# Two-layer selective scan, layer norm and top-two mixture-of-experts feed-forward block

A Trainium2 kernel in raw Bass, and a series of changes to it. Each change is traced through the code, then its result is given.

The kernel loads four batches of 512 tokens and runs a two-layer gated scan, whose second layer takes its inputs through the composed weights in `comp`. It then adds the projection to `xt`, normalises each of the four token chunks and applies eight experts weighted by `cw`. The experts run as 32 items (chunk times expert), in a software pipeline whose stages lag by `LAG2` and `LAG3`; the first two chunks are unrolled and the rest run in a `Fori` loop. PE fills eight PSUM banks that are reused under several names, ACT and Vector empty them, and Pool shares the elementwise work. All buffers are static, and every order between engines comes from an explicit semaphore increment and a matching `wait_ge`.

## The inputs

The reference program's inputs, by name, type and shape:

~~~text
L0_attn_shot_embeddings: float32 [4, 512, 128]
L0_attn_Wd: float32 [2, 128, 32]
L0_attn_bd: float32 [2, 32]
L0_attn_Wi: float32 [2, 128, 32]
L0_attn_bi: float32 [2, 32]
L0_attn_A_log: float32 [2, 32]
L0_attn_Wo: float32 [2, 32, 128]
L0_attn_bo: float32 [2, 128]
L0_attn_Ws: float32 [2, 32, 128]
L0_attn_bs: float32 [2, 128]
L0_attn_gamma: float32 [128]
L0_attn_beta: float32 [128]
L0_ffn_gate_w: float32 [8, 128]
L0_ffn_gate_b: float32 [8]
L0_ffn_w1: float32 [8, 128, 128]
L0_ffn_b1: float32 [8, 128]
L0_ffn_w2: float32 [8, 128, 128]
L0_ffn_b2: float32 [8, 128]
L0_ffn_w3: float32 [8, 128, 128]
L0_ffn_b3: float32 [8, 128]
~~~

## The kernel

This version passes the check below.

~~~python
from contextlib import ExitStack
import concourse.bass as bass
from concourse import mybir
F32 = mybir.dt.float32
F16 = mybir.dt.float16
ALU = mybir.AluOpType
ACT = mybir.ActivationFunctionType
AX = mybir.AxisListType
P = 128
B, S, D = 4, 512, 128
N = 32
L = 2
E = 8
J = S // P
ITEMS = J * E
EPS = 1e-5
WARM = (9, 0, 8)
AHEAD = 2
LAG2, LAG3 = 2, 4
DEPTH = 4
NORM_ACT, NORM_POOL, NORM_VECTOR = ((0,), (0, 1)), ((3,), (2, 3)), (1, 2)
GSTEPS = 18
CAP = 20.0
FAR = -1e30
R_BO, R_BS, R_BD, R_BI, R_A = 0, L, 2 * L, 3 * L, 4 * L
ROWS_SCAN = 5 * L
R_B1, R_B2, R_GW = ROWS_SCAN, ROWS_SCAN + E, ROWS_SCAN + 2 * E
ROWS_FFN = 3 * E
ROWS = ROWS_SCAN + ROWS_FFN
def program(nc, x_in, Wd, bd, Wi, bi, A_log, Wo, bo, Ws, bs, gate_w, gate_b, w1, b1, w2, b2, w3, b3, out):
    with ExitStack() as ctx:
        def sb(name, shape, dt=F32):
            return ctx.enter_context(nc.sbuf_tensor(name, shape, dt))
        def sem(name):
            return ctx.enter_context(nc.semaphore(name))
        bank = [ctx.enter_context(nc.psum_tensor(f"bank{i}", [P, 512], F32)) for i in range(8)]
        ZD, ZI = bank[0], bank[1]
        Z2H = [bank[0:2], [bank[7], bank[2]]]
        XT = bank[2:6]
        RB = bank[2]
        PROJ = [*bank[3:6], bank[2]]
        IDLE = bank[5]
        MISC = bank[6]
        WCEN, COMP = bank[7], bank[7]
        TR2 = [bank[7], bank[6], bank[6], bank[7]]
        GATE, CWT, B3P = bank[7], bank[7], [bank[6], bank[7], bank[6], bank[7]]
        Z1, Z2, Y = bank[0:2], bank[3:5], [bank[5], bank[2]]
        ident = sb("ident", [P, P])
        centre = sb("centre", [P, P])
        of_batch = sb("of_batch", [P, B])
        of_tile = sb("of_tile", [B * E, B])
        eps = sb("eps", [P, 1])
        first = sb("first", [P, E])
        rows = sb("rows", [ROWS_SCAN, P])
        rows_ffn = sb("rows_ffn", [ROWS_FFN, P])
        cols = sb("cols", [P, ROWS])
        wdi = sb("wdi", [P, L, 2, N])
        wcen = sb("wcen", [P, 2, N])
        wos0 = sb("wos0", [2 * N, D])
        wosT = sb("wosT", [P, 2, B, N])
        wdi1 = sb("wdi1", [P, 2, B, N])
        bobs = sb("bobs", [P, 2, D])
        bsum1 = sb("bsum1", [P, D])
        bsum0 = sb("bsum0", [P, 1])
        comp = sb("comp", [P, 2, 2, P])
        wos1 = sb("wos1", [P, 2, D])
        wo1 = sb("wo1", [P, B, D])
        ws1 = sb("ws1", [P, B, D])
        const2 = sb("const2", [P, 2])
        bias2 = sb("bias2", [P, 2])
        spa = sb("spa", [P, 4, L])
        nspa = sb("nspa", [P, L])
        gw16 = sb("gw16", [P, 2, E], F16)
        gb = sb("gb", [P, E])
        b3r = sb("b3r", [B * E, D])
        b3d = sb("b3d", [B * E, B, D])
        xt = sb("xt", [P, J, B, D])
        stats = sb("stats", [P, B, J, 6])
        var = sb("var", [P, 4, B, J])
        lnv1 = sb("lnv1", [P, B, J])
        rstd1 = sb("rstd1", [P, B, J])
        rexp = sb("rexp", [P, J, B, N])
        rb = sb("rb", [P, S])
        xT = sb("xT", [P, B, S])
        stats2 = sb("stats2", [P, J, B, 6])
        mv = sb("mv", [P, J, B, 2])
        lnv = sb("lnv", [P, J, B])
        rstd = sb("rstd", [P, J, B])
        nmr = sb("nmr", [P, J, B])
        xn = sb("xn", [P, 2, B, D])
        zd = sb("zd", [P, S])
        zi = sb("zi", [P, S])
        lowz = sb("lowz", [P, S])
        expz = sb("expz", [P, S])
        logz = sb("logz", [P, S])
        delta = sb("delta", [P, S])
        decay = sb("decay", [P, S])
        drive = sb("drive", [P, S])
        hs = sb("hs", [P, L, S])
        last = sb("last", [P, P])
        wf = sb("wf", [P, 3, E, D])
        wh = sb("wh", [P, 3, E, D], F16)
        wl = sb("wl", [P, 3, E, D], F16)
        xh = sb("xh", [P, J, 512], F16)
        xl = sb("xl", [P, J, 512], F16)
        r1 = sb("r1", [P, DEPTH, 512])
        h1 = sb("h1", [P, DEPTH, 512], F16)
        l1 = sb("l1", [P, DEPTH, 512], F16)
        r2 = sb("r2", [P, DEPTH, 512])
        h2 = sb("h2", [P, DEPTH, 512], F16)
        l2 = sb("l2", [P, DEPTH, 512], F16)
        T = J * B
        lg = sb("lg", [P, T, E])
        dl = sb("dl", [P, T, E])
        m1 = sb("m1", [P, T])
        m2 = sb("m2", [P, T])
        eq = sb("eq", [P, T, E])
        sc = sb("sc", [P, T, E])
        ms = sb("ms", [P, T])
        top1 = sb("top1", [P, T, E])
        top2 = sb("top2", [P, T, E])
        ex = sb("ex", [P, T, E])
        den = sb("den", [P, T])
        pr = sb("pr", [P, T, 2])
        cw = sb("cw", [P, T, E])
        cwT = sb("cwT", [B * E, J, P])
        x_here = [sem(f"x_here{b}") for b in range(B)]
        w_here = [sem(f"w_here{i}") for i in range(3)]
        rows_here, ffn_rows_here, wdi_here, wos_here, bobs_here, wos1_here, gb_here, b3_here = (
            sem(n) for n in ("rows_here", "ffn_rows_here", "wdi_here", "wos_here", "bobs_here", "wos1_here", "gb_here", "b3_here"))
        ident_done, pool_const, centre_done, masks_done, blocks_done = (
            sem(n) for n in ("ident_done", "pool_const", "centre_done", "masks_done", "blocks_done"))
        rowsT_mm, ffn_rowsT_mm, cols_done, ffn_cols_done, wcen_mm, wcen_done, wosT_mm, wosT_done, comp_mm, comp_done = (
            sem(n) for n in ("rowsT_mm", "ffn_rowsT_mm", "cols_done", "ffn_cols_done", "wcen_mm", "wcen_done", "wosT_mm", "wosT_done", "comp_mm", "comp_done"))
        xT_mm, xT_done, var_done, lnv1_done, rstd1_done, rexp_done, rb_mm, rb_done = (
            sem(n) for n in ("xT_mm", "xT_done", "var_done", "lnv1_done", "rstd1_done", "rexp_done", "rb_mm", "rb_done"))
        a_low, a_act, a_done = sem("a_low"), sem("a_act"), sem("a_done")
        zd_mm, zi_mm, zd_done, zi_done, z_low, z_exp, z_log, z_delta, z_decay, z_drive, scanned = (
            sem(n) for n in ("zd_mm", "zi_mm", "zd_done", "zi_done", "z_low", "z_exp", "z_log", "z_delta", "z_decay",
                             "z_drive", "scanned"))
        bsum_done, const_done, bias_mm, bias_done = (sem(n) for n in ("bsum_done", "const_done", "bias_mm", "bias_done"))
        biased, last_done, proj_mm = sem("biased"), sem("last_done"), sem("proj_mm")
        ln_stat, ln_log, ln_rstd, ln_nmr, norm_act, norm_pool, norm_vector, ln_tr, ln_hi, ln_lo = (
            sem(n) for n in ("ln_stat", "ln_log", "ln_rstd", "ln_nmr", "norm_act", "norm_pool", "norm_vector", "ln_tr", "ln_hi", "ln_lo"))
        gate_mm, gate_step, gate_exp, cwT_mm, cwT_done, b3_mm, b3_added = (
            sem(n) for n in ("gate_mm", "gate_step", "gate_exp", "cwT_mm", "cwT_done", "b3_mm", "b3_added"))
        wh_done, wl_done = sem("wh_done"), sem("wl_done")
        dve = sem("dve")
        z1_mm, z2_mm, y_mm = sem("z1_mm"), sem("z2_mm"), sem("y_mm")
        r1_done, h1_done, l1_done, r2_done, h2_done = (
            sem(n) for n in ("r1_done", "h1_done", "l1_done", "r2_done", "h2_done"))
        l2_pool, l2_dve, y_used = sem("l2_pool"), sem("l2_dve"), sem("y_used")
        last_tiles, stored = sem("last_tiles"), sem("stored")
        block = ctx.enter_context(nc.Block())
        def at(item, plus=1):
            c, k = item
            return c * E + (k + plus)
        def back(c, k, lag):
            return (c, k - lag) if k >= lag else (c - 1, k - lag + E)
        def real(item):
            c, k = item
            return not isinstance(c, int) or 0 <= c * E + k < ITEMS
        def wait(eng, s, value):
            if not isinstance(value, int) or value > 0:
                eng.wait_ge(s, value)
        def wait_l2(eng, item, plus=1):
            c, k = item[0], item[1] + plus - 1
            if k < 0:
                c, k = c - 1, k + E
            if isinstance(c, int) and c < 0:
                return
            wait(eng, l2_pool, c * (E // 2) + (k // 2 + 1))
            wait(eng, l2_dve, c * (E // 2) + ((k + 1) // 2))
        def over_items(eng, step, lag):
            for c in range(AHEAD):
                for k in range(E):
                    step(c, k)
            with eng.Fori(AHEAD, J) as c:
                for k in range(E):
                    step(c, k)
            for k in range(lag):
                step(J, k)
        def place(c, k):
            return c * E + k if isinstance(c, int) and c < AHEAD else None
        HALVES = [slice(0, S // 2), slice(S // 2, S)]
        def by_batch(psum):
            return psum[:, :].rearrange("p (b d) -> p b d", b=B)
        @block.sync
        def _(sp):
            for b in range(B):
                sp.dma_start(xt[:, :, b, :], x_in[b].rearrange("(j p) d -> p j d", p=P)).then_inc(x_here[b], 16)
            for r, v in ((R_BD, bd), (R_BI, bi), (R_A, A_log)):
                sp.dma_start(rows[r:r + L, :].rearrange("l (b n) -> l b n", b=B),
                             v.unsqueeze(1).to_broadcast([L, B, N])).then_inc(rows_here, 16)
            for r, v in ((R_BO, bo), (R_BS, bs)):
                sp.dma_start(rows[r:r + L, :], v).then_inc(rows_here, 16)
            for i, w in enumerate((w1, w2, w3)):
                sp.dma_start(wf[:, i, :, :], w.rearrange("e d o -> d e o")).then_inc(w_here[i], 16)
            for c in range(J - 1):
                sp.wait_ge(y_used, (c + 1) * E)
                sp.dma_start(out[:, c * P:(c + 1) * P, :].rearrange("b p d -> p b d"), xt[:, c, :, :]).then_inc(stored, 16)
            for b in range(B):
                if b < B - 1:
                    sp.wait_ge(last_tiles, b + 1)
                else:
                    sp.wait_ge(y_used, ITEMS)
                sp.dma_start(out[b, S - P:S, :], xt[:, J - 1, b, :]).then_inc(stored, 16)
            sp.wait_ge(stored, 16 * (J - 1 + B))
        @block.gpsimd
        def _(pool):
            pool.memset(ident[:, :], 0.0).then_inc(ident_done, 1)
            pool.wait_ge(ident_done, 1)
            pool.affine_select(out=ident[:, :], in_=ident[:, :], compare_op=ALU.not_equal, fill=1.0, base=0,
                               pattern=[[-1, P]], channel_multiplier=1).then_inc(ident_done, 1)
            for w, v in enumerate((Wo, Ws)):
                pool.dma_start(wos1[:, w, :], v[1].partition_broadcast(B)).then_inc(wos1_here, 16)
            for i, v in enumerate((bo, bs)):
                pool.dma_start(bobs[:, i, :], v[1].partition_broadcast(P)).then_inc(bobs_here, 16)
            for r, v in ((R_B1, b1), (R_B2, b2), (R_GW, gate_w)):
                pool.dma_start(rows_ffn[r - ROWS_SCAN:r - ROWS_SCAN + E, :], v).then_inc(ffn_rows_here, 16)
            pool.dma_start(b3r[:, :], b3.partition_broadcast(B)).then_inc(b3_here, 16)
            pool.dma_start(gb[:, :], gate_b.partition_broadcast(P)).then_inc(gb_here, 16)
            pool.wait_ge(masks_done, 2)
            pool.wait_ge(wos1_here, 32)
            for w, to in enumerate((wo1, ws1)):
                pool.tensor_tensor(to[:, :, :], wos1[:, w, :].unsqueeze(1).to_broadcast([P, B, D]),
                                   of_batch[:, :].unsqueeze(2).to_broadcast([P, B, D]), ALU.mult).then_inc(blocks_done, 1)
            pool.wait_ge(b3_here, 16)
            pool.wait_ge(blocks_done, 2)
            pool.tensor_tensor(b3d[:, :, :], b3r[:, :].unsqueeze(1).to_broadcast([B * E, B, D]),
                               of_tile[:, :].unsqueeze(2).to_broadcast([B * E, B, D]), ALU.mult).then_inc(blocks_done, 1)
            pool.wait_ge(bobs_here, 32)
            pool.tensor_tensor(bsum1[:, :], bobs[:, 0, :], bobs[:, 1, :], ALU.add).then_inc(biased, 1)
            pool.wait_ge(biased, 1)
            pool.wait_ge(xT_mm, B)
            pool.wait_ge(var_done, 1)
            for j in range(J):
                pool.tensor_tensor(xt[:, j, :, :], xt[:, j, :, :], bsum1[:, :].unsqueeze(1).to_broadcast([P, B, D]), ALU.add).then_inc(biased, 1)
            for i in range(3):
                pool.wait_ge(wh_done, i + 1)
                pool.tensor_tensor(wl[:, i, :, :], wf[:, i, :, :], wh[:, i, :, :], ALU.subtract).then_inc(wl_done, 1)
            def normalise(j):
                pool.wait_ge(ln_nmr, j + 1)
                if j >= 2:
                    pool.wait_ge(ln_tr, j - 1)
                for t in NORM_POOL[min(j, 1)]:
                    done = pool.tensor_scalar(xn[:, j % 2, t, :], xt[:, j, t, :], rstd[:, j, t:t + 1], nmr[:, j, t:t + 1],
                                              ALU.mult, ALU.add)
                done.then_inc(norm_pool, 1)
            normalise(0)
            normalise(1)
            def step(c, k):
                item = (c, k)
                if place(c, k) in (3, 5):
                    normalise({3: 2, 5: 3}[place(c, k)])
                if real(item):
                    pool.wait_ge(r1_done, at(item))
                    pool.wait_ge(h1_done, at(item))
                    wait(pool, z2_mm, at(item, 1 - DEPTH))
                    pool.tensor_tensor(l1[:, k % DEPTH, :], r1[:, k % DEPTH, :], h1[:, k % DEPTH, :], ALU.subtract).then_inc(l1_done, 1)
                item = back(c, k, LAG2)
                if real(item) and item[1] % 2 == 0:
                    q = item[1] % DEPTH
                    pool.wait_ge(h2_done, at(item))
                    wait(pool, y_mm, at(item, 1 - DEPTH))
                    pool.tensor_tensor(l2[:, q, :], r2[:, q, :], h2[:, q, :], ALU.subtract).then_inc(l2_pool, 1)
            over_items(pool, step, LAG2)
        @block.scalar
        def _(act):
            act.dma_start(wdi[:, :, 0, :], Wd.rearrange("l d n -> d l n")).then_inc(wdi_here, 16)
            act.dma_start(wdi[:, :, 1, :], Wi.rearrange("l d n -> d l n")).then_inc(wdi_here, 16)
            act.preload_act_table_set("natural_log_exp_and_others")
            act.dma_start(wos0[0:N, :], Wo[0]).then_inc(wos_here, 16)
            act.dma_start(wos0[N:2 * N, :], Ws[0]).then_inc(wos_here, 16)
            for b in range(B):
                act.wait_ge(xT_mm, b + 1)
                act.activation(xT[:, b, :], XT[b][:, :], ACT.Copy).then_inc(xT_done, 1)
            act.wait_ge(var_done, 4)
            act.activation(lnv1[:, :, :], var[:, 3, :, :], ACT.Ln, bias=eps[:, :], scale=1.0 / D).then_inc(lnv1_done, 1)
            act.wait_ge(lnv1_done, 1)
            act.activation(rstd1[:, :, :], lnv1[:, :, :], ACT.Exp, scale=-0.5).then_inc(rstd1_done, 1)
            act.wait_ge(rb_mm, 1)
            for h in HALVES:
                act.activation(rb[:, h], RB[:, h], ACT.Copy).then_inc(rb_done, 1)
            for l in range(L):
                if l == 0:
                    act.wait_ge(comp_mm, 1)
                    act.wait_ge(masks_done, 1)
                    for b in range(B):
                        blk = slice(b * N, (b + 1) * N)
                        done = act.activation(comp[:, :, :, blk], COMP[:, :].rearrange("p (w k m) -> p w k m", w=2, k=2)[:, :, :, blk],
                                              ACT.Copy, scale=of_batch[:, b:b + 1])
                    done.then_inc(comp_done, 1)
                for i, h in enumerate(HALVES):
                    n = 2 * l + i + 1
                    act.wait_ge(z_low, n)
                    act.activation(expz[:, h], lowz[:, h], ACT.Exp).then_inc(z_exp, 1)
                    if n == 1:
                        act.wait_ge(a_low, 1)
                        act.activation(spa[:, 1, :], spa[:, 0, :], ACT.Exp).then_inc(a_act, 1)
                    act.wait_ge(z_exp, n)
                    act.activation(logz[:, h], expz[:, h], ACT.Ln, bias=1.0).then_inc(z_log, 1)
                    if n == 1:
                        act.wait_ge(a_act, 1)
                        act.activation(spa[:, 2, :], spa[:, 1, :], ACT.Ln, bias=1.0).then_inc(a_act, 1)
                if l == 0:
                    act.wait_ge(a_done, 1)
                for i, h in enumerate(HALVES):
                    act.wait_ge(z_delta, 2 * l + i + 1)
                    act.activation(decay[:, h], delta[:, h], ACT.Exp, scale=nspa[:, l:l + 1]).then_inc(z_decay, 1)
                for i in ((0, 1), (2,))[l]:
                    act.wait_ge(w_here[i], 16)
                    act.activation(wh[:, i, :, :], wf[:, i, :, :], ACT.Copy).then_inc(wh_done, 1)
            def rstd_of(j):
                act.wait_ge(ln_stat, j + 1)
                act.activation(lnv[:, j, :], mv[:, j, :, 1], ACT.Ln, bias=eps[:, :]).then_inc(ln_log, 1)
                act.wait_ge(ln_log, j + 1)
                act.activation(rstd[:, j, :], lnv[:, j, :], ACT.Exp, scale=-0.5).then_inc(ln_rstd, 1)
            def normalise(j):
                act.wait_ge(ln_nmr, j + 1)
                if j >= 2:
                    act.wait_ge(ln_tr, j - 1)
                for t in NORM_ACT[min(j, 1)]:
                    done = act.activation(xn[:, j % 2, t, :], xt[:, j, t, :], ACT.Identity, bias=nmr[:, j, t:t + 1],
                                          scale=rstd[:, j, t:t + 1])
                done.then_inc(norm_act, 1)
            def high(j):
                act.wait_ge(ln_tr, j + 1)
                act.activation(xh[:, j, :], TR2[j][:, :], ACT.Copy).then_inc(ln_hi, 1)
            def gate_exps(h):
                tiles = slice(h * T // 2, (h + 1) * T // 2)
                act.wait_ge(gate_step, GSTEPS * h + 3)
                act.activation(ex[:, tiles, :], dl[:, tiles, :], ACT.Exp).then_inc(gate_exp, 1)
            rstd_of(0)
            normalise(0)
            high(0)
            rstd_of(1)
            normalise(1)
            meanwhile = {0: [(high, 1)], 1: [(rstd_of, 2)], 2: [(gate_exps, 0)], 3: [(normalise, 2)], 4: [(rstd_of, 3)],
                         5: [(high, 2), (normalise, 3)], 6: [(high, 3)], 9: [(gate_exps, 1)]}
            def step(c, k):
                item = (c, k)
                if real(item):
                    act.wait_ge(z1_mm, at(item))
                    wait(act, l1_done, at(item, 1 - DEPTH))
                    bias = cols[:, R_B1 + k:R_B1 + k + 1]
                    act.activation(r1[:, k % DEPTH, :], Z1[k % 2][:, :], ACT.Relu, bias=bias).then_inc(r1_done, 1)
                    wait(act, z2_mm, at(item, 1 - DEPTH))
                    act.activation(h1[:, k % DEPTH, :], Z1[k % 2][:, :], ACT.Relu, bias=bias).then_inc(h1_done, 1)
                item = back(c, k, LAG2)
                if real(item):
                    e = item[1]
                    act.wait_ge(z2_mm, at(item))
                    wait_l2(act, item, 1 - DEPTH)
                    act.activation(r2[:, e % DEPTH, :], Z2[e % 2][:, :], ACT.Relu, bias=cols[:, R_B2 + e:R_B2 + e + 1]).then_inc(r2_done, 1)
                for work, j in meanwhile.get(place(c, k), []):
                    work(j)
            over_items(act, step, LAG2)
        @block.vector
        def _(v):
            steps = [0]
            def then(done):
                steps[0] += 1
                done.then_inc(dve, 1)
                v.wait_ge(dve, steps[0])
            v.memset(eps[:, :], EPS)
            for e in range(E):
                done = v.memset(first[:, e:e + 1], float(E - e))
            done.then_inc(pool_const, 1)
            v.wait_ge(ident_done, 2)
            v.tensor_scalar(centre[:, :], ident[:, :], -1.0 / D, None, ALU.add).then_inc(centre_done, 1)
            v.tensor_reduce(of_batch[:, :], ident[:, :].rearrange("p (b n) -> p b n", b=B), AX.X, ALU.add).then_inc(masks_done, 1)
            v.tensor_reduce(of_tile[:, :], ident[0:B * E, 0:B * E].rearrange("p (t e) -> p t e", t=B), AX.X, ALU.add).then_inc(masks_done, 1)
            for b in range(B):
                v.wait_ge(x_here[b], 16)
                for j in range(J):
                    done = v.bn_stats(stats[:, b, j, :], xt[:, j, b, :])
                if b == 1:
                    v.wait_ge(wcen_mm, 1)
                    v.tensor_copy(wcen[:, :, :], WCEN[:, 0:2 * N].rearrange("p (w n) -> p w n", w=2)).then_inc(wcen_done, 1)
            then(done)
            v.tensor_tensor(var[:, 0, :, :], stats[:, :, :, 2], stats[:, :, :, 5], ALU.add).then_inc(var_done, 1)
            v.tensor_tensor(var[:, 1, :, :], stats[:, :, :, 1], stats[:, :, :, 4], ALU.subtract).then_inc(var_done, 1)
            v.wait_ge(var_done, 2)
            v.tensor_tensor(var[:, 2, :, :], var[:, 1, :, :], var[:, 1, :, :], ALU.mult).then_inc(var_done, 1)
            v.wait_ge(var_done, 3)
            v.scalar_tensor_tensor(var[:, 3, :, :], var[:, 2, :, :], D / 4.0, var[:, 0, :, :], ALU.mult, ALU.add).then_inc(var_done, 1)
            v.tensor_copy(wdi1[:, :, :, :], wdi[:, 1, :, :].unsqueeze(2).to_broadcast([P, 2, B, N]))
            v.wait_ge(wosT_mm, 1)
            v.tensor_copy(wosT[:, :, :, :], MISC[:, 64:64 + 2 * N].rearrange("p (w n) -> p w n", w=2).unsqueeze(2).to_broadcast([P, 2, B, N])).then_inc(wosT_done, 1)
            v.wait_ge(rstd1_done, 1)
            v.tensor_copy(rexp[:, :, :, :], rstd1[:, :, :].rearrange("p b j -> p j b").unsqueeze(3).to_broadcast([P, J, B, N])).then_inc(rexp_done, 1)
            for l in range(L):
                if l == 0:
                    v.wait_ge(zd_mm, 1)
                    for i, h in enumerate(HALVES):
                        v.wait_ge(rb_done, i + 1)
                        v.tensor_tensor(zd[:, h], ZD[:, h], rb[:, h], ALU.mult).then_inc(zd_done, 1)
                    v.wait_ge(rowsT_mm, 1)
                    v.tensor_copy(cols[:, 0:ROWS_SCAN], MISC[:, 0:ROWS_SCAN]).then_inc(cols_done, 1)
                    zs, bias_d, bias_i = [(zd[:, h], zi[:, h]) for h in HALVES], cols[:, R_BD:R_BD + 1], cols[:, R_BI:R_BI + 1]
                    v.wait_ge(cols_done, 1)
                else:
                    zs, bias_d, bias_i = [(Z2H[i][0][:, h], Z2H[i][1][:, h]) for i, h in enumerate(HALVES)], bias2[:, 0:1], bias2[:, 1:2]
                    v.wait_ge(bias_done, 1)
                for i, h in enumerate(HALVES):
                    if l == 0:
                        v.wait_ge(zd_done, i + 1)
                    else:
                        v.wait_ge(zd_mm, i + 2)
                    v.tensor_scalar(lowz[:, h], zs[i][0], bias_d, CAP, ALU.add, ALU.min).then_inc(z_low, 1)
                if l == 0:
                    v.tensor_scalar(spa[:, 0, :], cols[:, R_A:R_A + L], CAP, None, ALU.min).then_inc(a_low, 1)
                    v.tensor_tensor(bsum0[:, :], cols[:, R_BO:R_BO + 1], cols[:, R_BS:R_BS + 1], ALU.add).then_inc(bsum_done, 1)
                    v.wait_ge(zi_mm, 1)
                    v.tensor_tensor(zi[:, :], ZI[:, :], rb[:, :], ALU.mult).then_inc(zi_done, 1)
                    v.wait_ge(a_act, 2)
                    then(v.tensor_tensor(spa[:, 3, :], cols[:, R_A:R_A + L], spa[:, 2, :], ALU.max))
                    v.tensor_scalar(nspa[:, :], spa[:, 3, :], -1.0, None, ALU.mult).then_inc(a_done, 1)
                    v.wait_ge(comp_mm, 2)
                    v.tensor_tensor(const2[:, :], MISC[:, 128:130], cols[:, R_BD + 1:R_BI + 2:L], ALU.add).then_inc(const_done, 1)
                    v.wait_ge(zi_done, 1)
                def scan(i):
                    h, n = HALVES[i], 2 * l + i + 1
                    v.wait_ge(z_drive, n)
                    v.wait_ge(z_decay, n)
                    if i == 1:
                        v.wait_ge(scanned, n - 1)
                    v.tensor_tensor_scan(hs[:, l, h], decay[:, h], drive[:, h],
                                         0.0 if i == 0 else hs[:, l, h.start - 1:h.start], ALU.mult, ALU.add).then_inc(scanned, 1)
                for i, h in enumerate(HALVES):
                    v.wait_ge(z_log, 2 * l + i + 1)
                    v.scalar_tensor_tensor(delta[:, h], zs[i][0], bias_d, logz[:, h], ALU.add, ALU.max).then_inc(z_delta, 1)
                    if i == 1:
                        scan(0)
                    if l == 0:
                        v.wait_ge(zi_done, 1)
                    else:
                        v.wait_ge(zi_mm, i + 2)
                    v.wait_ge(z_delta, 2 * l + i + 1)
                    v.scalar_tensor_tensor(drive[:, h], zs[i][1], bias_i, delta[:, h], ALU.add, ALU.mult).then_inc(z_drive, 1)
                if l == 1:
                    v.wait_ge(ffn_rowsT_mm, 1)
                    v.tensor_copy(cols[:, ROWS_SCAN:ROWS], MISC[:, 0:ROWS_FFN]).then_inc(ffn_cols_done, 1)
                scan(1)
                if l == 0:
                    v.wait_ge(const_done, 1)
                    v.wait_ge(bias_mm, 2)
                    v.tensor_tensor(bias2[:, :], MISC[:, 132:134], const2[:, :], ALU.add).then_inc(bias_done, 1)
            v.wait_ge(scanned, 2 * L)
            v.tensor_copy(last[:, :], hs[:, 1, S - 1:S].to_broadcast([P, P])).then_inc(last_done, 1)
            v.wait_ge(ffn_cols_done, 1)
            then(v.tensor_copy(gw16[:, 0, :], cols[:, R_GW:R_GW + E]))
            v.tensor_tensor(gw16[:, 1, :], cols[:, R_GW:R_GW + E], gw16[:, 0, :], ALU.subtract)
            def add_proj(j):
                v.wait_ge(biased, j + 2)
                v.wait_ge(proj_mm, j + 1)
                then(v.tensor_tensor(xt[:, j, :, :], xt[:, j, :, :], by_batch(PROJ[j]), ALU.add))
            def low(j):
                v.wait_ge(ln_hi, j + 1)
                v.tensor_tensor(xl[:, j, :], TR2[j][:, :], xh[:, j, :], ALU.subtract).then_inc(ln_lo, 1)
            def weave(big, small):
                small = list(small)
                for work in big:
                    if small:
                        small.pop(0)()
                    work()
                for work in small:
                    work()
            def statistics(j, small=(), between=None):
                def moments(t):
                    done = v.bn_stats(stats2[:, j, t, :], xt[:, j, t, :])
                    if t == B - 1:
                        steps[0] += 1
                        done.then_inc(dve, 1)
                        if between:
                            between()
                        v.wait_ge(dve, steps[0])
                def aggregate(t):
                    done = v.bn_aggr(mv[:, j, t, :], stats2[:, j, t, :])
                    if t == B - 1:
                        done.then_inc(ln_stat, 1)
                weave([lambda t=t, f=f: f(t) for f in (moments, aggregate) for t in range(B)], small)
            def shift(j):
                v.wait_ge(ln_rstd, j + 1)
                v.wait_ge(ln_stat, j + 1)
                v.scalar_tensor_tensor(nmr[:, j, :], mv[:, j, :, 0], -1.0, rstd[:, j, :], ALU.mult, ALU.mult).then_inc(ln_nmr, 1)
            def gate_steps(h, which):
                return [lambda n=n: gate(h, n) for n in which]
            def gate(h, *which):
                tiles = slice(h * T // 2, (h + 1) * T // 2)
                wide = [P, T // 2, E]
                def over_e(t):
                    return t[:, tiles].unsqueeze(2).to_broadcast(wide)
                firsts = first[:, :].unsqueeze(1).to_broadcast(wide)
                for n in which:
                    if n == 0:
                        v.wait_ge(gate_mm, h + 1)
                        done = v.tensor_tensor(lg[:, tiles, :], GATE[:, 0:T // 2 * E].rearrange("p (t e) -> p t e", e=E),
                                               gb[:, :].unsqueeze(1).to_broadcast(wide), ALU.add)
                        done.then_inc(gate_step, 1)
                        continue
                    v.wait_ge(gate_step, GSTEPS * h + n)
                    if n == 1:
                        done = v.tensor_reduce(m1[:, tiles], lg[:, tiles, :], AX.X, ALU.max)
                    elif n == 2:
                        done = v.tensor_tensor(dl[:, tiles, :], lg[:, tiles, :], over_e(m1), ALU.subtract)
                    elif n == 3:
                        done = v.scalar_tensor_tensor(sc[:, tiles, :], dl[:, tiles, :], 0.0, firsts, ALU.is_equal, ALU.mult)
                    elif n in (4, 10):
                        done = v.tensor_reduce(ms[:, tiles], sc[:, tiles, :], AX.X, ALU.max)
                    elif n == 5:
                        done = v.tensor_tensor(top1[:, tiles, :], sc[:, tiles, :], over_e(ms), ALU.is_equal)
                    elif n == 6:
                        done = v.scalar_tensor_tensor(lg[:, tiles, :], top1[:, tiles, :], FAR, dl[:, tiles, :], ALU.mult, ALU.add)
                    elif n == 7:
                        done = v.tensor_reduce(m2[:, tiles], lg[:, tiles, :], AX.X, ALU.max)
                    elif n == 8:
                        done = v.tensor_tensor(eq[:, tiles, :], lg[:, tiles, :], over_e(m2), ALU.is_equal)
                    elif n == 9:
                        done = v.tensor_tensor(sc[:, tiles, :], eq[:, tiles, :], firsts, ALU.mult)
                    elif n == 11:
                        done = v.tensor_tensor(top2[:, tiles, :], sc[:, tiles, :], over_e(ms), ALU.is_equal)
                    elif n == 12:
                        v.wait_ge(gate_exp, h + 1)
                        done = v.tensor_reduce(den[:, tiles], ex[:, tiles, :], AX.X, ALU.add)
                    elif n == 13:
                        done = v.reciprocal(den[:, tiles], den[:, tiles])
                    elif n == 14:
                        done = v.tensor_tensor(pr[:, tiles, :], ex[:, tiles, 0:2], den[:, tiles].unsqueeze(2).to_broadcast([P, T // 2, 2]), ALU.mult)
                    elif n == 15:
                        done = v.tensor_tensor(top1[:, tiles, :], top1[:, tiles, :], pr[:, tiles, 0:1].to_broadcast(wide), ALU.mult)
                    elif n == 16:
                        done = v.tensor_tensor(top2[:, tiles, :], top2[:, tiles, :], pr[:, tiles, 1:2].to_broadcast(wide), ALU.mult)
                    else:
                        done = v.tensor_tensor(cw[:, tiles, :], top1[:, tiles, :], top2[:, tiles, :], ALU.add)
                    done.then_inc(gate_step, 1)
            v.wait_ge(pool_const, 1)
            add_proj(0)
            statistics(0)
            shift(0)
            v.wait_ge(ln_nmr, 1)
            for t in NORM_VECTOR:
                done = v.tensor_scalar(xn[:, 0, t, :], xt[:, 0, t, :], rstd[:, 0, t:t + 1], nmr[:, 0, t:t + 1], ALU.mult, ALU.add)
            done.then_inc(norm_vector, 1)
            add_proj(1)
            statistics(1, between=lambda: low(0))
            shift(1)
            add_proj(2)
            add_proj(3)
            statistics(2, between=lambda: low(1))
            v.wait_ge(gb_here, 16)
            gate(0, 0, 1, 2, 3, 4)
            def cwT_copy(h):
                v.wait_ge(cwT_mm, h + 1)
                v.tensor_copy(cwT[:, 2 * h:2 * h + 2, :], CWT[0:B * E, 256:512].rearrange("p (j q) -> p j q", j=2)).then_inc(cwT_done, 1)
            def add_b3(j):
                v.wait_ge(b3_mm, j + 1)
                if j == 0:
                    v.wait_ge(y_used, 6)
                v.tensor_tensor(xt[:, j, :, :], xt[:, j, :, :], by_batch(B3P[j]), ALU.add).then_inc(b3_added, 1)
            def before_sums(i):
                if i == 0:
                    shift(2)
                    statistics(3, gate_steps(0, range(5, 13)))
                if i == 1:
                    gate(0, *range(13, GSTEPS))
            def after_sums(i):
                if i in (2, 10):
                    cwT_copy(i // 10)
                if i == 2:
                    shift(3)
                if i in (3, 5):
                    low({3: 2, 5: 3}[i])
                if i in (7, 9, 12, 13):
                    add_b3({7: 0, 9: 1, 12: 2, 13: 3}[i])
            def step(c, k):
                i = place(c, k)
                item = (c, k)
                if real(item):
                    q = k % DEPTH
                    v.wait_ge(r2_done, at(item))
                    wait(v, y_mm, at(item, 1 - DEPTH))
                    v.tensor_copy(h2[:, q, :], r2[:, q, :]).then_inc(h2_done, 1)
                    if k % 2 == 1:
                        v.wait_ge(h2_done, at(item))
                        v.tensor_tensor(l2[:, q, :], r2[:, q, :], h2[:, q, :], ALU.subtract).then_inc(l2_dve, 1)
                if i is not None:
                    before_sums(i)
                item = back(c, k, LAG3 - LAG2)
                if real(item):
                    chunk, e = item
                    v.wait_ge(y_mm, at(item))
                    wait(v, y_used, at(item, 0))
                    if i in (2, 10):
                        v.wait_ge(gate_step, GSTEPS * (i // 10 + 1))
                    if i in (8, 10, E * AHEAD - 1):
                        v.wait_ge(b3_added, {8: 1, 10: 2}.get(i, J))
                    def weigh(t):
                        y = xt[:, chunk, t, :]
                        done = v.scalar_tensor_tensor(y, Y[e % 2][:, t * D:(t + 1) * D], cw[:, chunk * B + t, e:e + 1], y, ALU.mult, ALU.add)
                        if t == B - 1:
                            done.then_inc(y_used, 1)
                        elif isinstance(chunk, int) and chunk * E + e == ITEMS - 1:
                            done.then_inc(last_tiles, 1)
                    small = gate_steps(1, range(5 * (i - 6), min(5 * (i - 5), GSTEPS))) if i in (6, 7, 8, 9) else []
                    weave([lambda t=t: weigh(t) for t in range(B)], small)
                if i is not None:
                    after_sums(i)
            over_items(v, step, LAG3 - LAG2)
        @block.tensor
        def _(pe):
            def keep_warm(n):
                for _ in range(n):
                    pe.matmul(IDLE[:, 0:P], ident[:, :], ident[:, :], start=True, stop=True)
            pe.wait_ge(ident_done, 2)
            for b in range(B):
                pe.wait_ge(x_here[b], 16)
                for j in range(J):
                    done = pe.transpose(XT[b][:, j * P:(j + 1) * P], xt[:, j, b, :], ident[:, :])
                done.then_inc(xT_mm, 1)
                if b == 0:
                    pe.wait_ge(wdi_here, 32)
                    pe.wait_ge(centre_done, 1)
                    pe.matmul(WCEN[:, 0:2 * N], centre[:, :], wdi[:, 0, :, :], start=True, stop=True).then_inc(wcen_mm, 1)
            pe.wait_ge(wos_here, 32)
            pe.transpose(MISC[:, 64:64 + 2 * N], wos0[:, :], ident[0:2 * N, 0:2 * N]).then_inc(wosT_mm, 1)
            pe.wait_ge(wcen_done, 1)
            pe.wait_ge(xT_done, B)
            for kind, z, z_mm in ((0, ZD, zd_mm), (1, ZI, zi_mm)):
                for b in range(B):
                    done = pe.matmul(z[b * N:(b + 1) * N, :], wcen[:, kind, :], xT[:, b, :], start=True, stop=True)
                done.then_inc(z_mm, 1)
                if kind == 0:
                    pe.wait_ge(rexp_done, 1)
                    for j in range(J):
                        done = pe.transpose(RB[:, j * P:(j + 1) * P], rexp[:, j, :, :], ident[:, :])
                    done.then_inc(rb_mm, 1)
                    pe.wait_ge(wosT_done, 1)
                    pe.wait_ge(rows_here, 16 * 5)
                    pe.transpose(MISC[:, 0:ROWS_SCAN], rows[:, :], ident[0:ROWS_SCAN, 0:ROWS_SCAN]).then_inc(rowsT_mm, 1)
                    for w in range(2):
                        done = pe.matmul(COMP[:, w * 2 * P:(w + 1) * 2 * P], wosT[:, w, :, :], wdi1[:, :, :, :], start=True, stop=True)
                    done.then_inc(comp_mm, 1)
            pe.wait_ge(cols_done, 1)
            pe.wait_ge(bsum_done, 1)
            for kind in range(2):
                done = pe.matmul(MISC[:, 128 + kind:129 + kind], wdi1[:, kind, :, :], bsum0[:, :], start=True, stop=True)
            done.then_inc(comp_mm, 1)
            keep_warm(WARM[0])
            pe.wait_ge(zi_done, 1)
            pe.wait_ge(comp_done, 1)
            pe.wait_ge(const_done, 1)
            def inputs(i, kind, z_mm):
                pe.matmul(Z2H[i][kind][:, HALVES[i]], comp[:, 0, kind, :], hs[:, 0, HALVES[i]], start=True, stop=True).then_inc(z_mm, 1)
            pe.wait_ge(scanned, 1)
            inputs(0, 0, zd_mm)
            keep_warm(WARM[1])
            pe.wait_ge(scanned, 2)
            for kind in range(2):
                pe.matmul(MISC[:, 132 + kind:133 + kind], comp[:, 1, kind, :], hs[:, 0, S - 1:S], start=True, stop=True).then_inc(bias_mm, 1)
            inputs(1, 0, zd_mm)
            inputs(0, 1, zi_mm)
            inputs(1, 1, zi_mm)
            pe.wait_ge(ffn_rows_here, 16 * 3)
            pe.wait_ge(bias_done, 1)
            pe.transpose(MISC[:, 0:ROWS_FFN], rows_ffn[:, :], ident[0:ROWS_FFN, 0:ROWS_FFN]).then_inc(ffn_rowsT_mm, 1)
            keep_warm(WARM[2])
            pe.wait_ge(blocks_done, 2)
            pe.wait_ge(scanned, 3)
            def proj_hidden(j):
                if j == J // 2:
                    pe.wait_ge(scanned, 4)
                pe.matmul(PROJ[j][:, :], hs[:, 1, j * P:(j + 1) * P], wo1[:, :, :], start=True, stop=False)
            def proj_class(j):
                if j == 0:
                    pe.wait_ge(last_done, 1)
                pe.matmul(PROJ[j][:, :], last[:, :], ws1[:, :, :], start=False, stop=True).then_inc(proj_mm, 1)
            for j in range(J - 1):
                proj_hidden(j)
                proj_class(j)
            def transposes(j):
                pe.wait_ge(norm_act, j + 1)
                pe.wait_ge(norm_pool, j + 1)
                if j == 0:
                    pe.wait_ge(norm_vector, 1)
                if j == 3:
                    pe.wait_ge(cwT_done, 1)
                for t in range(B):
                    done = pe.transpose(TR2[j][:, t * P:(t + 1) * P], xn[:, j % 2, t, :], ident[:, :])
                done.then_inc(ln_tr, 1)
            def gates(h):
                pe.wait_ge(ln_lo, 2 * h + 2)
                if h == 1:
                    pe.wait_ge(gate_step, 1)
                    pe.wait_ge(cwT_done, 1)
                for n in range(T // 2):
                    j, to, tok = 2 * h + n // B, GATE[:, n * E:(n + 1) * E], slice(n % B * P, (n % B + 1) * P)
                    pe.matmul(to, xh[:, j, tok], gw16[:, 0, :], start=True, stop=False)
                    pe.matmul(to, xl[:, j, tok], gw16[:, 0, :], start=False, stop=False)
                    done = pe.matmul(to, xh[:, j, tok], gw16[:, 1, :], start=False, stop=True)
                done.then_inc(gate_mm, 1)
            def weights_transposed(h):
                pe.wait_ge(gate_step, GSTEPS * (h + 1))
                if h == 1:
                    pe.wait_ge(b3_added, 2)
                for n in range(2):
                    j = 2 * h + n
                    done = pe.transpose(CWT[0:B * E, 256 + n * P:256 + (n + 1) * P], cw[:, j * B:(j + 1) * B, :], ident[:, :])
                done.then_inc(cwT_mm, 1)
            def b3_term(j):
                if j == 0:
                    pe.wait_ge(blocks_done, 3)
                    pe.wait_ge(ln_lo, J)
                elif j == 1:
                    pe.wait_ge(gate_step, GSTEPS + 1)
                elif j == 3:
                    pe.wait_ge(cwT_done, 2)
                else:
                    pe.wait_ge(cwT_done, 2)
                    pe.wait_ge(b3_added, 1)
                pe.matmul(B3P[j][:, :], cwT[:, j, :], b3d[:, :, :], start=True, stop=True).then_inc(b3_mm, 1)
            transposes(0)
            proj_hidden(J - 1)
            meanwhile = {0: [(proj_class, 3), (transposes, 1)], 5: [(transposes, 2), (weights_transposed, 0)], 6: [(transposes, 3)], 9: [(gates, 1), (b3_term, 0)],
                          10: [(b3_term, 1)], 13: [(weights_transposed, 1)], 14: [(b3_term, 2)], 15: [(b3_term, 3)]}
            def step(c, k):
                item = (c, k)
                i = place(c, k)
                if real(item):
                    layernormed = c + 1 if i is not None else J
                    if i == 0:
                        pe.wait_ge(wl_done, 1)
                    if k == 0:
                        pe.wait_ge(ln_hi, layernormed)
                    wait(pe, h1_done, at(item, -1))
                    z = Z1[k % 2][:, :]
                    pe.matmul(z, wh[:, 0, k, :], xh[:, c, :], start=True, stop=False)
                    pe.matmul(z, wl[:, 0, k, :], xh[:, c, :], start=False, stop=False)
                    if k == 0:
                        pe.wait_ge(ln_lo, layernormed)
                    pe.matmul(z, wh[:, 0, k, :], xl[:, c, :], start=False, stop=True).then_inc(z1_mm, 1)
                if i == 2:
                    gates(0)
                item = back(c, k, LAG2)
                if real(item):
                    e, q = item[1], item[1] % DEPTH
                    if i == LAG2:
                        pe.wait_ge(wl_done, 2)
                    if i in (LAG2, LAG2 + 1):
                        pe.wait_ge(ln_stat, e + 1)
                    wait(pe, r2_done, at(item, -1))
                    pe.wait_ge(h1_done, at(item))
                    z = Z2[e % 2][:, :]
                    pe.matmul(z, wh[:, 1, e, :], h1[:, q, :], start=True, stop=False)
                    pe.matmul(z, wl[:, 1, e, :], h1[:, q, :], start=False, stop=False)
                    pe.wait_ge(l1_done, at(item))
                    pe.matmul(z, wh[:, 1, e, :], l1[:, q, :], start=False, stop=True).then_inc(z2_mm, 1)
                item = back(c, k, LAG3)
                if real(item):
                    e, q = item[1], item[1] % DEPTH
                    wait(pe, y_used, at(item, -1))
                    if i == LAG3:
                        pe.wait_ge(wl_done, 3)
                    if i in (LAG3, LAG3 + 1):
                        pe.wait_ge(ln_stat, e + 3)
                    pe.wait_ge(h2_done, at(item))
                    for n, (h, w) in enumerate(((h2, wh), (h2, wl), (l2, wh))):
                        if n == 2:
                            wait_l2(pe, item)
                        for t in range(B):
                            done = pe.matmul(Y[e % 2][:, t * D:(t + 1) * D], h[:, q, t * P:(t + 1) * P], w[:, 2, e, :],
                                             start=(n, t) == (0, 0), stop=(n, t) == (2, B - 1), skip_group_check=True)
                    done.then_inc(y_mm, 1)
                for work, j in meanwhile.get(i, []):
                    work(j)
            over_items(pe, step, LAG3)
_INS = ["L0_attn_shot_embeddings", "L0_attn_Wd", "L0_attn_bd", "L0_attn_Wi", "L0_attn_bi", "L0_attn_A_log", "L0_attn_Wo",
        "L0_attn_bo", "L0_attn_Ws", "L0_attn_bs", "L0_ffn_gate_w", "L0_ffn_gate_b", "L0_ffn_w1", "L0_ffn_b1", "L0_ffn_w2",
        "L0_ffn_b2", "L0_ffn_w3", "L0_ffn_b3"]
def kernel(**inputs):
    import numpy as _np
    import concourse.bacc as _bacc
    from concourse.bass_utils import run_bass_kernel_spmd as _run
    nc = _bacc.Bacc("TRN2", target_bir_lowering=False, num_devices=1)
    arrays, args = {}, []
    for name in _INS:
        a = _np.ascontiguousarray(inputs[name])
        arrays[f"in_{name}"] = a
        args.append(nc.dram_tensor(f"in_{name}", a.shape, mybir.dt.from_np(a.dtype), kind="ExternalInput").ap())
    args.append(nc.dram_tensor("result", [B, S, D], F32, kind="ExternalOutput").ap())
    program(nc, *args)
    r = _run(nc, [arrays], core_ids=[0])
    return r.results[0]["result"]
~~~

## The check

Each version is built for the chip and then run in the instruction-level simulator with its race detector on. The run must end, and the outputs must be finite and agree with the reference within bounds. A version can fail by a data race (a PSUM bank conflict among them), a semaphore race, a deadlock, NaN or inf, wrong values, a read of memory that it has not written, or a refusal by the build. The simulator fills memory that was never written with NaN and refuses most reads of bytes that still belong to an earlier tile.

## Change 1, to the kernel above

~~~diff
--- before.py
+++ after.py
@@ -14,7 +14,7 @@
 J = S // P
 ITEMS = J * E
 EPS = 1e-5
-WARM = (9, 0, 8)
+WARM = (10, 0, 12)
 AHEAD = 2
 LAG2, LAG3 = 2, 4
 DEPTH = 4
@@ -280,17 +280,8 @@
             act.wait_ge(lnv1_done, 1)
             act.activation(rstd1[:, :, :], lnv1[:, :, :], ACT.Exp, scale=-0.5).then_inc(rstd1_done, 1)
             act.wait_ge(rb_mm, 1)
-            for h in HALVES:
-                act.activation(rb[:, h], RB[:, h], ACT.Copy).then_inc(rb_done, 1)
+            act.activation(rb[:, :], RB[:, :], ACT.Copy).then_inc(rb_done, 1)
             for l in range(L):
-                if l == 0:
-                    act.wait_ge(comp_mm, 1)
-                    act.wait_ge(masks_done, 1)
-                    for b in range(B):
-                        blk = slice(b * N, (b + 1) * N)
-                        done = act.activation(comp[:, :, :, blk], COMP[:, :].rearrange("p (w k m) -> p w k m", w=2, k=2)[:, :, :, blk],
-                                              ACT.Copy, scale=of_batch[:, b:b + 1])
-                    done.then_inc(comp_done, 1)
                 for i, h in enumerate(HALVES):
                     n = 2 * l + i + 1
                     act.wait_ge(z_low, n)
@@ -308,6 +299,14 @@
                 for i, h in enumerate(HALVES):
                     act.wait_ge(z_delta, 2 * l + i + 1)
                     act.activation(decay[:, h], delta[:, h], ACT.Exp, scale=nspa[:, l:l + 1]).then_inc(z_decay, 1)
+                if l == 0:
+                    act.wait_ge(comp_mm, 1)
+                    act.wait_ge(masks_done, 1)
+                    for b in range(B):
+                        blk = slice(b * N, (b + 1) * N)
+                        done = act.activation(comp[:, :, :, blk], COMP[:, :].rearrange("p (w k m) -> p w k m", w=2, k=2)[:, :, :, blk],
+                                              ACT.Copy, scale=of_batch[:, b:b + 1])
+                    done.then_inc(comp_done, 1)
                 for i in ((0, 1), (2,))[l]:
                     act.wait_ge(w_here[i], 16)
                     act.activation(wh[:, i, :, :], wf[:, i, :, :], ACT.Copy).then_inc(wh_done, 1)
@@ -392,9 +391,9 @@
             v.tensor_copy(rexp[:, :, :, :], rstd1[:, :, :].rearrange("p b j -> p j b").unsqueeze(3).to_broadcast([P, J, B, N])).then_inc(rexp_done, 1)
             for l in range(L):
                 if l == 0:
+                    v.wait_ge(rb_done, 1)
                     v.wait_ge(zd_mm, 1)
-                    for i, h in enumerate(HALVES):
-                        v.wait_ge(rb_done, i + 1)
+                    for h in HALVES:
                         v.tensor_tensor(zd[:, h], ZD[:, h], rb[:, h], ALU.mult).then_inc(zd_done, 1)
                     v.wait_ge(rowsT_mm, 1)
                     v.tensor_copy(cols[:, 0:ROWS_SCAN], MISC[:, 0:ROWS_SCAN]).then_inc(cols_done, 1)
@@ -445,7 +444,7 @@
                 scan(1)
                 if l == 0:
                     v.wait_ge(const_done, 1)
-                    v.wait_ge(bias_mm, 2)
+                    v.wait_ge(bias_mm, 1)
                     v.tensor_tensor(bias2[:, :], MISC[:, 132:134], const2[:, :], ALU.add).then_inc(bias_done, 1)
             v.wait_ge(scanned, 2 * L)
             v.tensor_copy(last[:, :], hs[:, 1, S - 1:S].to_broadcast([P, P])).then_inc(last_done, 1)
@@ -485,6 +484,9 @@
                 v.wait_ge(ln_rstd, j + 1)
                 v.wait_ge(ln_stat, j + 1)
                 v.scalar_tensor_tensor(nmr[:, j, :], mv[:, j, :, 0], -1.0, rstd[:, j, :], ALU.mult, ALU.mult).then_inc(ln_nmr, 1)
+            def low(j):
+                v.wait_ge(ln_hi, j + 1)
+                v.tensor_tensor(xl[:, j, :], TR2[j][:, :], xh[:, j, :], ALU.subtract).then_inc(ln_lo, 1)
             def gate_steps(h, which):
                 return [lambda n=n: gate(h, n) for n in which]
             def gate(h, *which):
@@ -544,11 +546,13 @@
                 done = v.tensor_scalar(xn[:, 0, t, :], xt[:, 0, t, :], rstd[:, 0, t:t + 1], nmr[:, 0, t:t + 1], ALU.mult, ALU.add)
             done.then_inc(norm_vector, 1)
             add_proj(1)
-            statistics(1, between=lambda: low(0))
+            statistics(1)
+            low(0)
             shift(1)
             add_proj(2)
             add_proj(3)
-            statistics(2, between=lambda: low(1))
+            statistics(2)
+            low(1)
             v.wait_ge(gb_here, 16)
             gate(0, 0, 1, 2, 3, 4)
             def cwT_copy(h):
@@ -658,7 +662,8 @@
             keep_warm(WARM[1])
             pe.wait_ge(scanned, 2)
             for kind in range(2):
-                pe.matmul(MISC[:, 132 + kind:133 + kind], comp[:, 1, kind, :], hs[:, 0, S - 1:S], start=True, stop=True).then_inc(bias_mm, 1)
+                done = pe.matmul(MISC[:, 132 + kind:133 + kind], comp[:, 1, kind, :], hs[:, 0, S - 1:S], start=True, stop=True)
+            done.then_inc(bias_mm, 1)
             inputs(1, 0, zd_mm)
             inputs(0, 1, zi_mm)
             inputs(1, 1, zi_mm)
@@ -679,6 +684,7 @@
             for j in range(J - 1):
                 proj_hidden(j)
                 proj_class(j)
+            proj_hidden(J - 1)
             def transposes(j):
                 pe.wait_ge(norm_act, j + 1)
                 pe.wait_ge(norm_pool, j + 1)
@@ -721,7 +727,6 @@
                     pe.wait_ge(b3_added, 1)
                 pe.matmul(B3P[j][:, :], cwT[:, j, :], b3d[:, :, :], start=True, stop=True).then_inc(b3_mm, 1)
             transposes(0)
-            proj_hidden(J - 1)
             meanwhile = {0: [(proj_class, 3), (transposes, 1)], 5: [(transposes, 2), (weights_transposed, 0)], 6: [(transposes, 3)], 9: [(gates, 1), (b3_term, 0)],
                           10: [(b3_term, 1)], 13: [(weights_transposed, 1)], 14: [(b3_term, 2)], 15: [(b3_term, 3)]}
             def step(c, k):
~~~

The change raises two WARM counts, issues the rb copy and the bias_mm signal once each, moves the comp copies after the decay activations, runs low after statistics, and issues proj_hidden(J - 1) before transposes(0). Two things are to be checked: whether everything ACT awaits before comp_done can arrive without PE passing comp_done, and whether bank[2]'s last reads finish before proj_hidden(J - 1) writes it.

At `l == 0` ACT now waits for `z_low` 1 and 2, `a_low` 1, `a_done` 1, `z_delta` 1 and 2, `comp_mm` 1 and `masks_done` 1 before it raises `comp_done`. From PE, Vector needs `wcen_mm`, `wosT_mm`, `zd_mm`, `rowsT_mm`, `zi_mm` and `comp_mm` 2 to serve these, and ACT's earlier copies need `xT_mm` and `rb_mm`. PE issues all of them above `pe.wait_ge(comp_done, 1)`. Vector issues the second `delta`, which makes `z_delta` 2, ahead of `scan(0)`, so no scan is needed either. No circle forms.

bank[2] is last read as `Z2H[1][1]`, by the `drive` of layer 1's second half, which makes `z_drive` 4. `scan(1)` waits for that before it makes `scanned` 4, and `proj_hidden(2)` waits for `scanned` 4 ahead of `proj_hidden(J - 1)`. `transposes(0)` writes bank[7], so the open group in bank[2] is untouched.

The one `bias_mm` increment sits on the second matmul. The Trainium skill's page "TensorE: Matmul & The Clock Gate" states that matmuls complete in program order, so count 1 covers both columns.

Verdict: it passes the check.

Result: the version passed the check.

## Change 2, on top of change 1

~~~diff
--- before.py
+++ after.py
@@ -455,9 +455,6 @@
                 v.wait_ge(biased, j + 2)
                 v.wait_ge(proj_mm, j + 1)
                 then(v.tensor_tensor(xt[:, j, :, :], xt[:, j, :, :], by_batch(PROJ[j]), ALU.add))
-            def low(j):
-                v.wait_ge(ln_hi, j + 1)
-                v.tensor_tensor(xl[:, j, :], TR2[j][:, :], xh[:, j, :], ALU.subtract).then_inc(ln_lo, 1)
             def weave(big, small):
                 small = list(small)
                 for work in big:
@@ -466,15 +463,11 @@
                     work()
                 for work in small:
                     work()
-            def statistics(j, small=(), between=None):
+            def statistics(j, small=()):
                 def moments(t):
                     done = v.bn_stats(stats2[:, j, t, :], xt[:, j, t, :])
                     if t == B - 1:
-                        steps[0] += 1
-                        done.then_inc(dve, 1)
-                        if between:
-                            between()
-                        v.wait_ge(dve, steps[0])
+                        then(done)
                 def aggregate(t):
                     done = v.bn_aggr(mv[:, j, t, :], stats2[:, j, t, :])
                     if t == B - 1:
@@ -641,11 +634,11 @@
                         done = pe.transpose(RB[:, j * P:(j + 1) * P], rexp[:, j, :, :], ident[:, :])
                     done.then_inc(rb_mm, 1)
                     pe.wait_ge(wosT_done, 1)
-                    pe.wait_ge(rows_here, 16 * 5)
-                    pe.transpose(MISC[:, 0:ROWS_SCAN], rows[:, :], ident[0:ROWS_SCAN, 0:ROWS_SCAN]).then_inc(rowsT_mm, 1)
                     for w in range(2):
                         done = pe.matmul(COMP[:, w * 2 * P:(w + 1) * 2 * P], wosT[:, w, :, :], wdi1[:, :, :, :], start=True, stop=True)
                     done.then_inc(comp_mm, 1)
+                    pe.wait_ge(rows_here, 16 * 5)
+                    pe.transpose(MISC[:, 0:ROWS_SCAN], rows[:, :], ident[0:ROWS_SCAN, 0:ROWS_SCAN]).then_inc(rowsT_mm, 1)
             pe.wait_ge(cols_done, 1)
             pe.wait_ge(bsum_done, 1)
             for kind in range(2):
~~~

The change removes the first definition of low and the between argument of statistics, and issues the two COMP matmuls before the wait on rows_here and the transpose of rows into MISC. Two things are to be checked: whether the COMP matmuls' inputs and bank are ready without the rows_here wait ahead of them, and whether the remaining low is defined before every call that reaches it.

The COMP matmuls read `wosT` and `wdi1`. Vector writes `wdi1`, then `wosT`, and the second copy carries `wosT_done`. The Trainium skill's page "PSUM — Partial Sum Buffer" states that the VectorE queue is strict FIFO, so the later copy's `wosT_done` 1 stands behind both copies, and `pe.wait_ge(wosT_done, 1)` still stands ahead of the loop. The version before relied on the same wait, since neither `rows_here` nor the transpose of `rows` orders Vector's copies. bank[7] earlier held `WCEN`; its reader raises `wcen_done`, which PE awaits before the z matmuls. `rows` feeds only the transpose into `MISC`, bank[6], which keeps its wait for five DMAs, `16 * 5`. `comp_mm` still reaches 1 here and 2 after the `bsum0` matmuls, as ACT and Vector expect.

The remaining `def low(j):` follows `shift`. The calls `low(0)` and `low(1)` stand further down, after `statistics(1)` and `statistics(2)`, and those for 2 and 3 sit in `after_sums`, which `step` calls later still. No call passes `between`, and `then(done)` makes the same `dve` increment and wait.

Verdict: it passes the check.

Result: the version passed the check.

## Change 3, to the kernel above

This one passes the check and is taken as given; later changes start from it.

~~~diff
--- before.py
+++ after.py
@@ -14,7 +14,7 @@
 J = S // P
 ITEMS = J * E
 EPS = 1e-5
-WARM = (9, 0, 8)
+WARM = (10, 0, 9)
 AHEAD = 2
 LAG2, LAG3 = 2, 4
 DEPTH = 4
~~~

## Change 4, on top of change 3

~~~diff
--- before.py
+++ after.py
@@ -392,9 +392,9 @@
             v.tensor_copy(rexp[:, :, :, :], rstd1[:, :, :].rearrange("p b j -> p j b").unsqueeze(3).to_broadcast([P, J, B, N])).then_inc(rexp_done, 1)
             for l in range(L):
                 if l == 0:
+                    v.wait_ge(rb_done, 1)
                     v.wait_ge(zd_mm, 1)
-                    for i, h in enumerate(HALVES):
-                        v.wait_ge(rb_done, i + 1)
+                    for h in HALVES:
                         v.tensor_tensor(zd[:, h], ZD[:, h], rb[:, h], ALU.mult).then_inc(zd_done, 1)
                     v.wait_ge(rowsT_mm, 1)
                     v.tensor_copy(cols[:, 0:ROWS_SCAN], MISC[:, 0:ROWS_SCAN]).then_inc(cols_done, 1)
~~~

The change replaces Vector's per-half waits on rb_done with a single wait for 1 ahead of the zd_mm wait, leaving ACT's copies of RB as they are. Two things are to be checked: whether rb_done at 1 means that both halves of rb read for zd are written, and whether the later zi multiply, which reads all of rb, is ordered after ACT's last write to rb.

ACT still runs `for h in HALVES:` over two copies of `RB`, and each copy ends in `.then_inc(rb_done, 1)`. Count 1 means columns 0 to 255 of `rb` are written; columns 256 to 511 are written only at count 2. Vector now passes on count 1 and then on `zd_mm` 1. PE raises `zd_mm` before `rb_mm`, so it precedes both of ACT's copies and orders neither. The first multiply reads columns 0 to 255 and is ordered. The second reads columns 256 to 511 with no wait on the copy that writes them. ACT and Vector run independently, so only their relative speed separates that read from the write: a data race on `rb`.

The zi multiply reads `rb[:, :]`. Before it Vector waits on `rowsT_mm`, `cols_done`, `zd_done` and `zi_mm`; on the way to `rowsT_mm` and `zi_mm` PE waits on `rexp_done`, `wosT_done` and `rows_here`, never on `rb_done`. That read is unordered as well, but the second zd multiply stands earlier in Vector's program and is met first.

Verdict: it fails with a data race.

Result: the version failed with a data race.

~~~text
RaceCondition: Single-core race (core 0)
READ(rb) without proper synchronization with prior op WRITE(rb) which is Activation instruction #12, but this READ is only synchronized with Activation instructions through #11.
Prior Instruction I-316 : ACT Activation out=[dt.float32@rb_set+256:[[512, 128], [1, 256]]] in=[dt.float32@bank2_set+256:[[512, 128], [1, 256]], 0, 1, 0] func=ActivationFunctionType.Copy  update:S[rb_done]++1
Current Instruction I-703 : DVE TensorTensor out=[dt.float32@zd_set+256:[[512, 128], [1, 256]]] in=[dt.float32@bank0_set+256:[[512, 128], [1, 256]], dt.float32@rb_set+256:[[512, 128], [1, 256]]] op=AluOpType.mult  update:S[zd_done]++1
~~~
